# A change to a kernel

A Trainium2 kernel in raw Bass for eight cores. Each change is traced through the code before it is run; then its result is given, and at the end why.

## The inputs

From the reference program:

~~~python
kernel_name = 'mk_conv_seq_d4_conv_nchw16_3e5210'
~~~

The reference program's inputs, by name, type and shape, before any split over the cores:

~~~text
x: float32 [8, 16, 512, 512]
L0_conv_w1: float32 [16, 16, 3, 3]
L0_conv_b1: float32 [16]
L0_conv_w2: float32 [16, 16, 3, 3]
L0_conv_b2: float32 [16]
L1_conv_w1: float32 [16, 16, 3, 3]
L1_conv_b1: float32 [16]
L1_conv_w2: float32 [16, 16, 3, 3]
L1_conv_b2: float32 [16]
L2_conv_w1: float32 [16, 16, 3, 3]
L2_conv_b1: float32 [16]
L2_conv_w2: float32 [16, 16, 3, 3]
L2_conv_b2: float32 [16]
L3_conv_W1: float32 [1, 32]
L3_conv_b1: float32 [32]
L3_conv_W2: float32 [32, 16]
L3_conv_b2: float32 [16]
L3_conv_c: float32 []
L3_conv_L_multiplier: float32 []
L3_conv_init_L: float32 []
~~~

## The kernel

This version passes the check below.

~~~python
from contextlib import ExitStack
import numpy as np
import concourse.bass as bass
from concourse import mybir
ALU = mybir.AluOpType
ACT = mybir.ActivationFunctionType
F32 = mybir.dt.float32
CORES = 8
P = 128
IMAGES, CH, ROWS, COLS = 8, 16, 512, 512
Q = 32
HALF = 64
STEPS = 32
CONVS = 6
HIDDEN = 32
EPS = 1e-6
WIDTH = COLS + 2
PLANE = COLS // 2
TILES = 4
SHARED = (0, 2, 4)
TURNED = (0, 0, 1, 1, 0, 0, 1)
NEAR = (3, 3, 3, 2, 2, 3)
FAR = (5, 3, 4, 2, 5, 3)
SUMS = 3
PAIR_SUMS = 2
NEAR_SUMS = {0: 2, 2: 3, 4: 2}
LAG = 3.0
X_LAG = 1.3
def order():
    done, ended, jobs, now = [0] * CONVS, {}, [], 0.0
    while len(jobs) < CONVS * STEPS:
        best = None
        for c in range(CONVS):
            k, L = done[c], c + 1
            if k == STEPS or (c and done[c - 1] <= min(k + 1, STEPS - 1)):
                continue
            if L < CONVS and (k >= done[L] + NEAR[L] or k >= done[L] + FAR[L]):
                continue
            if L < CONVS and L % 2 == 0 and k >= done[L + 1] + FAR[L]:
                continue
            if c == 0 and k >= done[1] + FAR[0]:
                continue
            ready = ended[c - 1, min(k + 1, STEPS - 1)] + LAG if c else X_LAG * k
            if best is None or (max(ready, now), -c) < best[:2]:
                best = (max(ready, now), -c, c, k)
        start, _, c, k = best
        now = start + (0.83 if c in SHARED else 1.0) + (0.33 if c == CONVS - 1 else 0.0)
        ended[c, k] = now
        done[c] += 1
        jobs.append((c, k))
    return jobs
JOBS = order()
SHARED_TURNS = {job: n for n, job in enumerate(job for job in JOBS if job[0] in SHARED)}
WARMING = 4
REACH = 256 + 4 * (STEPS - 1) + 2
TABLE = REACH + COLS
SMALL = (("conv_bias", CONVS), ("w1", 1), ("b1", 1), ("out_bias", 1), ("scalars", 3))
LARGE = (("row_index", TILES * STEPS), ("w2", Q), ("distance", TABLE))
def parity(L, f):
    return (f + TURNED[L]) % 2
def seam(c, k, h, f):
    L, t = c + 1, parity(c + 1, f)
    if (h, f // 2) == (0, 0):
        first = 4 * k + 2 * t - 6 + L
        return first == -1 if L % 2 else first in (-2, 0)
    return L == CONVS and (h, f // 2, k, t) == (1, 1, STEPS - 1, 1)
def conv_kernel(nc, x, weights, small, large, out):
    with ExitStack() as ctx:
        def sb(name, shape, dt=F32):
            return ctx.enter_context(nc.sbuf_tensor(name, shape, dt))
        def sem(name):
            return ctx.enter_context(nc.semaphore(name))
        w_sb = [sb(f"w{c}", [P, 5 if c in SHARED else 3, 2, 2, Q]) for c in range(CONVS)]
        small_sb = sb("small_sb", [P, sum(n for _, n in SMALL)])
        large_sb = sb("large_sb", [P, sum(n for _, n in LARGE)])
        parts = {}
        for held, names in ((small_sb, SMALL), (large_sb, LARGE)):
            at = 0
            for name, n in names:
                parts[name] = held[:, at:at + n]
                at += n
        bias_sb, w1, b1, out_bias, scalars = (parts[n] for n, _ in SMALL)
        row_sb, w2, dist_sb = (parts[n] for n, _ in LARGE)
        nears = [sb(f"near{L}", [P, NEAR[L], 2, WIDTH]) for L in range(CONVS)]
        fars = [sb(f"far{L}", [P, FAR[L], 2, WIDTH]) for L in range(CONVS)]
        near_sums = {L: sb(f"near_sums{L}", [P, NEAR_SUMS[L], 2, PLANE]) for L in SHARED}
        far_sums = {L: sb(f"far_sums{L}", [P, PAIR_SUMS, 2, PLANE]) for L in SHARED}
        shared_sb = sb("shared_sb", [P, 2, 2, PLANE])
        hidden = sb("hidden", [P, TILES, COLS])
        magnitude = sb("magnitude", [P, 4])
        final_bias = sb("final_bias", [P, 1])
        kept = [None] + [nc.dram_tensor(f"kept{L}", (2, Q, 2, WIDTH), F32, kind="Internal").ap() for L in range(1, CONVS)]
        ps = ctx.enter_context(nc.psum_tensor("ps", [P, 8, COLS], F32))
        small_in, large_in = sem("small_in"), sem("large_in")
        weights_in = [sem(f"weights_in{c}") for c in range(CONVS)]
        x_near_in = [sem(f"x_near_in{i}") for i in range(NEAR[0])]
        x_far_in = [sem(f"x_far_in{i}") for i in range(FAR[0])]
        zeros_made, padded = sem("zeros_made"), sem("padded")
        prep_v, prep_a = sem("prep_v"), sem("prep_a")
        final_bias_made = sem("final_bias_made")
        hidden_made, hidden_read = sem("hidden_made"), sem("hidden_read")
        conv_done = [sem(f"conv_done{c}") for c in range(CONVS)]
        near_made = [None] + [sem(f"near_made{L}") for L in range(1, CONVS + 1)]
        far_made = [None] + [sem(f"far_made{L}") for L in range(1, CONVS)]
        next_in = [None] + [[sem(f"next_in{L}_{i}") for i in range(FAR[L])] for L in range(1, CONVS)]
        weights_made = {c: sem(f"weights_made{c}") for c in SHARED}
        near_sums_made = {c: sem(f"near_sums_made{c}") for c in SHARED}
        far_sums_made = {c: sem(f"far_sums_made{c}") for c in SHARED}
        shared_done, shared_read = sem("shared_done"), sem("shared_read")
        added = {c: sem(f"added{c}") for c in SHARED}
        kept_in = [None] + [sem(f"kept_in{L}") for L in range(1, CONVS)]
        out_stored = [sem(f"out_stored{i}") for i in range(FAR[4])]
        block = ctx.enter_context(nc.Block())
        def half(h):
            return slice(HALF * h, HALF * (h + 1))
        def quad(q):
            return slice(Q * q, Q * (q + 1))
        def near(L, k):
            return nears[L][:, k % NEAR[L], :, :]
        def far(L, k):
            return fars[L][:, k % FAR[L], :, :]
        def sums(j):
            at = 2 * (j % SUMS)
            return ps[:, at:at + 2, :]
        def next_done(L, k):
            return next_in[L][k % FAR[L]], 32 * (k // FAR[L] + 1)
        shared = ps[:, 2 * SUMS:2 * SUMS + 2, 0:PLANE]
        def by_parity(L, slot):
            if L in SHARED:
                return slot.rearrange("p s (o n) -> p s o n", o=2)[:, :, :, 0:PLANE]
            return slot[:, :, 1:COLS + 1].rearrange("p s (n o) -> p s o n", o=2)
        def sums_by_parity(j, c):
            if c in SHARED:
                return sums(j).rearrange("p s (o n) -> p s o n", o=2)
            return sums(j).rearrange("p s (n o) -> p s o n", o=2)
        @block.sync
        def _(sp):
            def hand_on(L, k):
                sp.wait_ge(far_made[L], k + 1)
                if k < STEPS - 1:
                    sp.wait_ge(near_made[L], k + 2)
                else:
                    sp.wait_ge(kept_in[L], 48 if L % 2 else 64)
                for i, q in enumerate((quad(TURNED[L]), quad(2 + TURNED[L]))):
                    src = near(L, k + 1)[q, :, :] if k < STEPS - 1 else kept[L][i]
                    sp.dma_start(far(L, k)[q, :, :], src).then_inc(next_in[L][k % FAR[L]], 16)
            def keep(L):
                src, dst = near(L, 0), kept[L]
                low, high = quad(TURNED[L]), quad(2 + TURNED[L])
                sp.wait_ge(near_made[L], 1)
                if L % 2 == 0:
                    for i, (q, other) in enumerate(((low, high), (high, low))):
                        sp.dma_start(dst[i, :, 0, :], src[q, 1, :]).then_inc(kept_in[L], 16)
                        sp.dma_start(dst[i, :, 1, :], src[other, 0, :]).then_inc(kept_in[L], 16)
                else:
                    sp.dma_start(dst[0], src[high, :, :]).then_inc(kept_in[L], 16)
                    sp.dma_start(dst[1, :, 0, :], src[low, 1, :]).then_inc(kept_in[L], 16)
                    sp.dma_start(dst[1, :, 1, :], src[low, 0, :]).then_inc(kept_in[L], 16)
            for k in range(3):
                sp.dma_start(near(0, k), x[k, 0]).then_inc(x_near_in[k], 16)
                sp.dma_start(far(0, k), x[k, 1]).then_inc(x_far_in[k], 16)
            sp.dma_start(w_sb[1][:, 0:3, :, :, :], weights[:, 1]).then_inc(weights_in[1], 16)
            sp.wait_ge(padded, 1)
            for c, k in JOBS:
                L = c + 1
                if L < CONVS and k == 0:
                    keep(L)
                if L < CONVS and k > 0:
                    hand_on(L, k - 1)
                if L < CONVS and k == STEPS - 1:
                    hand_on(L, k)
        @block.tensor
        def _(pe):
            def position(k, to):
                pe.wait_ge(hidden_made, k + 1)
                for f in range(TILES):
                    for h in range(2):
                        mm = pe.matmul(to[quad(f), h, :], w2[half(h), :], hidden[half(h), f, :],
                                       start=True, stop=False)
                mm.then_inc(hidden_read, 1)
            def wait_near(c, k):
                if c == 0:
                    pe.wait_ge(x_near_in[k % NEAR[0]], 16 * (k // NEAR[0] + 1))
                else:
                    pe.wait_ge(near_made[c], k + 1)
            def wait_far(c, k):
                if c == 0:
                    pe.wait_ge(x_far_in[k % FAR[0]], 16 * (k // FAR[0] + 1))
                else:
                    pe.wait_ge(*next_done(c, k))
            def wait_banks(j, c, k):
                if j >= SUMS:
                    before, at = JOBS[j - SUMS]
                    if before in SHARED:
                        pe.wait_ge(added[before], at + 1)
                    else:
                        pe.wait_ge(near_made[before + 1], at + 1)
                        if before % 2 == 0:
                            pe.wait_ge(far_made[before + 1], at + 1)
                if c in SHARED and SHARED_TURNS[c, k] > 0:
                    pe.wait_ge(shared_read, SHARED_TURNS[c, k])
            def columns(c):
                if c not in SHARED:
                    return [(i, i, 0, COLS, i == 0, i == 2) for i in range(3)]
                return [(0, PLANE, 0, PLANE, True, False), (3, PLANE + 1, 0, PLANE, False, True), None,
                        (4, 0, PLANE, PLANE, True, False), (2, 1, PLANE, PLANE, False, True)]
            def conv(j, c, k):
                to, L = sums(j), c + 1
                if k == 0:
                    pe.wait_ge(weights_in[c], 16)
                    if c in SHARED:
                        pe.wait_ge(weights_made[c], 1)
                wait_banks(j, c, k)
                if L == CONVS:
                    position(k, to)
                for n, step in enumerate(columns(c)):
                    for t in range(2):
                        if n == 0:
                            (wait_far if t else wait_near)(c, k)
                        if step is None:
                            pe.wait_ge(far_sums_made[c] if t else near_sums_made[c], k + 1)
                            src = far_sums[c][:, k % PAIR_SUMS, :, :] if t else near_sums[c][:, k % NEAR_SUMS[c], :, :]
                            i, first, at, count, start, stop = 1, 0, 0, PLANE, True, True
                        else:
                            src = far(c, k) if t else near(c, k)
                            i, first, at, count, start, stop = step
                        for f in range(TILES):
                            if parity(L, f) != t:
                                continue
                            for h in range(2):
                                end = 1 if seam(c, k, h, f) else 0
                                tile = shared[quad(f), h, :] if step is None else to[quad(f), h, at:at + count]
                                mm = pe.matmul(tile, w_sb[c][half(h), i, t, end, :],
                                               src[half(h), f // 2, first:first + count],
                                               start=start and L < CONVS, stop=stop)
                    if step is None:
                        mm.then_inc(shared_done, 1)
                mm.then_inc(conv_done[c], 1)
            pe.wait_ge(zeros_made, 1)
            for _ in range(WARMING):
                for f in range(TILES):
                    for h in range(2):
                        pe.matmul(ps[quad(f), 6 + h, :], hidden[half(h), 0, 0:Q], hidden[half(h), 0, :], start=True, stop=True)
            pe.wait_ge(padded, 1)
            for j, (c, k) in enumerate(JOBS):
                conv(j, c, k)
        @block.gpsimd
        def _(pool):
            def pair_sums(src, to):
                both = by_parity(0, src)
                return nc.gpsimd.tensor_tensor(to, both[:, :, 0, :], both[:, :, 1, :], ALU.add)
            def input_sums(k):
                if k >= NEAR_SUMS[0]:
                    pool.wait_ge(conv_done[0], k - NEAR_SUMS[0] + 1)
                pool.wait_ge(x_near_in[k % NEAR[0]], 16 * (k // NEAR[0] + 1))
                pair_sums(near(0, k), near_sums[0][:, k % NEAR_SUMS[0], :, :]).then_inc(near_sums_made[0], 1)
                pool.wait_ge(x_far_in[k % FAR[0]], 16 * (k // FAR[0] + 1))
                pair_sums(far(0, k), far_sums[0][:, k % PAIR_SUMS, :, :]).then_inc(far_sums_made[0], 1)
            def complete_sums(L, k):
                pool.wait_ge(*next_done(L, k))
                if k >= PAIR_SUMS:
                    pool.wait_ge(conv_done[L], k - PAIR_SUMS + 1)
                pair_sums(far(L, k), far_sums[L][:, k % PAIR_SUMS, :, :]).then_inc(far_sums_made[L], 1)
            for L in range(CONVS):
                at = slice(PLANE, WIDTH, PLANE + 1) if L in SHARED else slice(0, WIDTH, WIDTH - 1)
                if L > 0:
                    nc.gpsimd.memset(nears[L][:, :, :, at], 0.0)
                    last = nc.gpsimd.memset(fars[L][:, :, :, at], 0.0)
            last.then_inc(padded, 1)
            if 0 in SHARED:
                input_sums(0)
            for c, k in JOBS:
                L = c + 1
                if c == 0 and 0 in SHARED and k + 1 < STEPS:
                    input_sums(k + 1)
                if L in SHARED and k > 0:
                    complete_sums(L, k - 1)
                if L in SHARED and k == STEPS - 1:
                    complete_sums(L, k)
        @block.scalar
        def _(act):
            def prepare():
                act.wait_ge(prep_v, 5)
                nc.scalar.activation(dist_sb, dist_sb, ACT.Ln, bias=1.0).then_inc(prep_a, 1)
                nc.scalar.activation(row_sb, row_sb, ACT.Ln, bias=1.0).then_inc(prep_a, 1)
            def hidden_rows(k):
                if k == 0:
                    act.wait_ge(prep_v, 8)
                    act.wait_ge(prep_a, 2)
                else:
                    act.wait_ge(hidden_read, k)
                for f in range(TILES):
                    row = 256 * (f // 2) + 4 * k + 2 * parity(CONVS, f)
                    width = COLS if k == 0 else min(COLS, row + P + 2)
                    at, which = REACH - row, f * STEPS + k
                    made = nc.scalar.activation(hidden[:, f, 0:width], dist_sb[:, at:at + width], ACT.Relu,
                                                bias=b1, scale=row_sb[:, which:which + 1])
                made.then_inc(hidden_made, 1)
            def read_shared(c, k):
                n = SHARED_TURNS[c, k]
                act.wait_ge(shared_done, n + 1)
                if n >= 2:
                    before, at = list(SHARED_TURNS)[n - 2]
                    act.wait_ge(added[before], at + 1)
                nc.scalar.activation(shared_sb[:, n % 2, :, :], shared, ACT.Identity,
                                     bias=bias_sb[:, c:c + 1]).then_inc(shared_read, 1)
            def relu_level(j, c, k):
                L = c + 1
                to = near(L, k)[:, :, 1:COLS + 1]
                if c in SHARED:
                    read_shared(c, k)
                    act.wait_ge(added[c], k + 1)
                    nc.scalar.activation(to, to, ACT.Relu).then_inc(near_made[L], 1)
                    act.wait_ge(near_made[L], k + 1)
                else:
                    act.wait_ge(conv_done[c], k + 1)
                    if k >= NEAR[L]:
                        act.wait_ge(conv_done[L], k - NEAR[L] + 1)
                    if k == NEAR[L]:
                        act.wait_ge(kept_in[L], 48)
                    nc.scalar.activation(to, sums(j), ACT.Relu, bias=bias_sb[:, c:c + 1]).then_inc(near_made[L], 1)
                if k >= FAR[L]:
                    act.wait_ge(conv_done[L], k - FAR[L] + 1)
                if c in SHARED:
                    nc.scalar.activation(far(L, k)[:, :, 1:COLS + 1], to, ACT.Copy).then_inc(far_made[L], 1)
                else:
                    nc.scalar.activation(far(L, k)[:, :, 1:COLS + 1], sums(j), ACT.Relu,
                                         bias=bias_sb[:, c:c + 1]).then_inc(far_made[L], 1)
            def transfers(c, k):
                if c == 0 and k + NEAR[0] < STEPS:
                    act.wait_ge(conv_done[0], k + 1)
                    if 0 in SHARED:
                        act.wait_ge(near_sums_made[0], k + 1)
                    load_near(k + NEAR[0])
                if c == 0 and k < 2:
                    load_far(k + 3)
                    load_weights(k + 2)
                if c == 1 and k + FAR[0] < STEPS:
                    act.wait_ge(conv_done[0], k + 1)
                    act.wait_ge(near_made[2], k + 1)
                    if 0 in SHARED:
                        act.wait_ge(far_sums_made[0], k + 1)
                    load_far(k + FAR[0])
                if c == 1 and k == 1:
                    act.dma_start(large_sb[:, :], large).then_inc(large_in, 16)
                if c == 1 and 2 <= k < 4:
                    load_weights(k + 2)
                if c == 5:
                    act.wait_ge(near_made[6], k + 1)
                    act.dma_start(out[k], far(4, k)).then_inc(out_stored[k % FAR[4]], 16)
            def load_near(k):
                act.dma_start(near(0, k), x[k, 0]).then_inc(x_near_in[k % NEAR[0]], 16)
            def load_far(k):
                act.dma_start(far(0, k), x[k, 1]).then_inc(x_far_in[k % FAR[0]], 16)
            def load_weights(c):
                act.dma_start(w_sb[c][:, 0:3, :, :, :], weights[:, c]).then_inc(weights_in[c], 16)
            act.dma_start(w_sb[0][:, 0:3, :, :, :], weights[:, 0]).then_inc(weights_in[0], 16)
            act.dma_start(small_sb[:, :], small).then_inc(small_in, 16)
            act.wait_ge(zeros_made, 1)
            nc.scalar.activation(magnitude[:, 3:4], hidden[:, 0, 0:1], ACT.Ln, bias=1.0)
            act.wait_ge(small_in, 16)
            act.wait_ge(padded, 1)
            issued = 0
            for j, (c, k) in enumerate(JOBS):
                if c % 2 == 0:
                    relu_level(j, c, k)
                    for turn in JOBS[issued:j + 1]:
                        transfers(*turn)
                    issued = j + 1
                if c == 2 and k == 0:
                    prepare()
                if c == 4 and k == 0:
                    hidden_rows(0)
                if c == 5 and k + 1 < STEPS:
                    hidden_rows(k + 1)
            for turn in JOBS[issued:]:
                transfers(*turn)
            for i in range(FAR[4]):
                act.wait_ge(out_stored[i], 16 * ((STEPS - 1 - i) // FAR[4] + 1))
        @block.vector
        def _(dve):
            def prepare():
                dve.wait_ge(large_in, 16)
                product, abs_c, threshold = magnitude[:, 0:1], magnitude[:, 1:2], magnitude[:, 2:3]
                nc.vector.tensor_tensor(product, scalars[:, 1:2], scalars[:, 2:3], ALU.mult).then_inc(prep_v, 1)
                nc.vector.scalar_tensor_tensor(out=abs_c, in0=scalars[:, 0:1], scalar=-1.0, in1=scalars[:, 0:1],
                                               op0=ALU.mult, op1=ALU.max).then_inc(prep_v, 1)
                dve.wait_ge(prep_v, 2)
                nc.vector.scalar_tensor_tensor(out=threshold, in0=product, scalar=-1.0, in1=product,
                                               op0=ALU.mult, op1=ALU.max).then_inc(prep_v, 1)
                nc.vector.tensor_scalar(dist_sb, dist_sb, abs_c, None, ALU.mult).then_inc(prep_v, 1)
                dve.wait_ge(prep_v, 3)
                nc.vector.tensor_scalar(row_sb, row_sb, threshold, abs_c, ALU.max, ALU.mult).then_inc(prep_v, 1)
            def prepare_rows():
                dve.wait_ge(prep_a, 2)
                nc.vector.tensor_scalar(row_sb, row_sb, EPS, None, ALU.add).then_inc(prep_v, 1)
                dve.wait_ge(prep_v, 6)
                nc.vector.reciprocal(row_sb, row_sb).then_inc(prep_v, 1)
                dve.wait_ge(prep_v, 7)
                nc.vector.tensor_scalar(row_sb, row_sb, w1, None, ALU.mult).then_inc(prep_v, 1)
            def weight_sums(c):
                dve.wait_ge(weights_in[c], 16)
                a_b_c = w_sb[c].rearrange("p i t e n -> p i (t e n)")
                nc.vector.tensor_tensor(a_b_c[:, 3, :], a_b_c[:, 2, :], a_b_c[:, 1, :], ALU.subtract)
                nc.vector.tensor_tensor(a_b_c[:, 4, :], a_b_c[:, 0, :], a_b_c[:, 1, :],
                                        ALU.subtract).then_inc(weights_made[c], 1)
            def add_shared(j, c, k):
                L = c + 1
                dve.wait_ge(conv_done[c], k + 1)
                if k >= NEAR[L]:
                    dve.wait_ge(conv_done[L], k - NEAR[L] + 1)
                if k == NEAR[L]:
                    dve.wait_ge(kept_in[L], 48)
                dve.wait_ge(shared_read, SHARED_TURNS[c, k] + 1)
                both = shared_sb[:, SHARED_TURNS[c, k] % 2, :, :].unsqueeze(2).broadcast_to((P, 2, 2, PLANE))
                nc.vector.tensor_tensor(by_parity(L, near(L, k)), sums_by_parity(j, c), both,
                                        ALU.add).then_inc(added[c], 1)
            def residual_level(j, c, k):
                L = c + 1
                dve.wait_ge(conv_done[c], k + 1)
                if L == 2:
                    dve.wait_ge(x_far_in[k % FAR[0]], 16 * (k // FAR[0] + 1))
                else:
                    dve.wait_ge(*next_done(L - 2, k))
                if L < CONVS:
                    if k >= NEAR[L]:
                        dve.wait_ge(conv_done[L], k - NEAR[L] + 1)
                        dve.wait_ge(far_made[L], k - NEAR[L] + 1)
                    if k == NEAR[L]:
                        dve.wait_ge(kept_in[L], 64)
                else:
                    dve.wait_ge(conv_done[4], k + 1)
                old = by_parity(L - 2, far(L - 2, k))
                to = old if L == CONVS else by_parity(L, near(L, k))
                bias = final_bias[:, 0:1] if L == CONVS else bias_sb[:, c:c + 1]
                for strip in range(2):
                    part = nc.vector.scalar_tensor_tensor(
                        out=to[:, strip, :, :], in0=sums_by_parity(j, c)[:, strip, :, :], scalar=bias,
                        in1=old[:, strip, :, :], op0=ALU.add, op1=ALU.add)
                part.then_inc(near_made[L], 1)
                if L < CONVS:
                    if k >= FAR[L]:
                        dve.wait_ge(conv_done[L], k - FAR[L] + 1)
                        dve.wait_ge(near_made[L + 2], k - FAR[L] + 1)
                        if L == 4:
                            dve.wait_ge(out_stored[k % FAR[4]], 16 * (k // FAR[4]))
                    dve.wait_ge(near_made[L], k + 1)
                    nc.vector.tensor_copy(out=far(L, k)[:, :, 0:WIDTH - 1],
                                          in_=near(L, k)[:, :, 0:WIDTH - 1]).then_inc(far_made[L], 1)
                    if L in SHARED:
                        if k >= NEAR_SUMS[L]:
                            dve.wait_ge(conv_done[L], k - NEAR_SUMS[L] + 1)
                        both = by_parity(L, near(L, k))
                        nc.vector.tensor_tensor(near_sums[L][:, k % NEAR_SUMS[L], :, :], both[:, :, 0, :],
                                                both[:, :, 1, :], ALU.add).then_inc(near_sums_made[L], 1)
            nc.vector.memset(hidden[:, 0, :], 0.0).then_inc(zeros_made, 1)
            if 0 in SHARED:
                weight_sums(0)
            dve.wait_ge(small_in, 16)
            nc.vector.tensor_tensor(final_bias[:, :], bias_sb[:, 5:6], out_bias, ALU.add).then_inc(final_bias_made, 1)
            dve.wait_ge(padded, 1)
            dve.wait_ge(final_bias_made, 1)
            for j, (c, k) in enumerate(JOBS):
                if c % 2:
                    residual_level(j, c, k)
                elif c in SHARED:
                    add_shared(j, c, k)
                if c == 2 and k == 0:
                    prepare()
                if c == 3 and k == 0:
                    prepare_rows()
                if k == 0 and c + 1 in SHARED:
                    weight_sums(c + 1)
def tiles_of(w, c):
    w = np.transpose(w, (2, 3, 1, 0))
    L = c + 1
    pairs = np.zeros((2, 2, CH, 2, 2, 3, 2, CH), w.dtype)
    for shift in range(3):
        for pair, row_in, row_out, dy in ((0, 0, 0, 0), (0, 1, 0, 1), (0, 1, 1, 0),
                                          (1, 0, 0, 2), (1, 0, 1, 1), (1, 1, 1, 2)):
            pairs[pair, row_in, :, :, :, shift, row_out, :] = w[dy, shift][:, None, None, :]
    if L % 2:
        pairs[0, 1, :, :, 1, :, 1, :] = 0
        pairs[1, 0, :, :, 1, :, 0, :] = 0
    else:
        begins = (3 - L // 2) % 2
        pairs[0, 0, :, begins, 1, :, 0, :] = 0
        pairs[1, 1, :, 1 - begins, 1, :, 1, :] = 0
    quads = np.empty_like(pairs)
    for t in range(2):
        for pair in range(2):
            quads[(t + pair + TURNED[c]) % 2, :, :, t] = pairs[pair, :, :, t]
    return np.tile(quads.reshape(HALF, 2, 2, 3, Q).transpose(0, 3, 1, 2, 4), (2, 1, 1, 1, 1))
def kernel(**inputs):
    import concourse.bacc as bacc
    from concourse.bass_utils import run_bass_kernel_spmd
    a = {k: np.asarray(v) for k, v in inputs.items()}
    f32 = np.float32
    def placed(L):
        return np.arange(COLS) % 2 * (PLANE + 1) + np.arange(COLS) // 2 if L in SHARED else np.arange(COLS) + 1
    def tiled(v):
        def pairs(first):
            return np.roll(v, -first, 1).reshape(CH, 2, 2, STEPS, 2, 2, COLS).transpose(3, 1, 4, 5, 0, 2, 6)
        near = pairs(-6)
        far = np.array(near)
        far[:, :, 0] = pairs(-2)[:, :, 0]
        tiles = np.zeros((STEPS, 2, P, 2, WIDTH), v.dtype)
        for i, level in enumerate((near, far)):
            tiles[:, i, :, :, placed(0)] = level.reshape(STEPS, P, 2, COLS).transpose(3, 0, 1, 2)
        return tiles
    convs = [(a[f"L{n}_conv_w{i}"], a[f"L{n}_conv_b{i}"]) for n in range(3) for i in (1, 2)]
    w2 = np.zeros((2, 2, HIDDEN, 2, CH), f32)
    for e in range(2):
        w2[:, e, :, e, :] = a["L3_conv_W2"]
    group = P * np.arange(2)[:, None] + np.arange(2)
    distance = np.maximum(REACH + group.reshape(4, 1) - np.arange(TABLE), 0)
    f, k = np.arange(TILES)[:, None], np.arange(STEPS)
    rows = (256 * (f // 2) + 4 * k + 2 * parity(CONVS, f)).reshape(1, -1) + group.reshape(4, 1)
    constants = {
        "conv_bias": np.stack([np.tile(b, 8) for _, b in convs], 1),
        "w1": np.tile(a["L3_conv_W1"].reshape(HIDDEN), 4),
        "b1": np.tile(a["L3_conv_b1"], 4),
        "out_bias": np.tile(a["L3_conv_b2"], 8),
        "scalars": np.tile(np.stack([a["L3_conv_c"], a["L3_conv_L_multiplier"], a["L3_conv_init_L"]]), P),
        "row_index": np.repeat(rows.astype(f32), Q, 0),
        "w2": w2,
        "distance": np.repeat(distance.astype(f32), Q, 0),
    }
    shared = {
        "weights": np.stack([tiles_of(w, c) for c, (w, _) in enumerate(convs)], 1),
        "small": np.concatenate([constants[n].reshape(P, -1) for n, _ in SMALL], 1),
        "large": np.concatenate([constants[n].reshape(P, -1) for n, _ in LARGE], 1),
    }
    shared = {name: np.ascontiguousarray(v) for name, v in shared.items()}
    in_maps = [{"x": tiled(a["x"][n]), **shared} for n in range(CORES)]
    nc = bacc.Bacc("TRN2", target_bir_lowering=False, num_devices=1)
    aps = {name: nc.dram_tensor(name, v.shape, mybir.dt.from_np(v.dtype), kind="ExternalInput").ap()
           for name, v in in_maps[0].items()}
    out = nc.dram_tensor("out", (STEPS, P, 2, WIDTH), F32, kind="ExternalOutput").ap()
    conv_kernel(nc, out=out, **aps)
    results = run_bass_kernel_spmd(nc, in_maps, core_ids=list(range(CORES))).results
    images = [np.asarray(r["out"])[:, :, :, placed(4)].reshape(STEPS, 2, 2, 2, CH, 2, COLS)[:, :, ::-1 if TURNED[CONVS] else 1]
              .transpose(4, 1, 5, 0, 2, 3, 6).reshape(CH, ROWS, COLS) for r in results]
    return np.stack(images)
~~~

## The check

Each version is built for the chip and then run in the instruction-level simulator with its race detector on. The run must end, and the outputs must be finite and agree with the reference within bounds. A version can fail by a data race, a semaphore race, a deadlock, NaN or inf, wrong values, a read of memory that it has not written, or a refusal by the build. The simulator fills memory that was never written with NaN and refuses most reads of bytes that still belong to an earlier tile.

## Change 1, to the kernel above

~~~diff
--- before.py
+++ after.py
@@ -17,15 +17,15 @@
 WIDTH = COLS + 2
 PLANE = COLS // 2
 TILES = 4
-SHARED = (0, 2, 4)
+SHARED = (2, 4)
 TURNED = (0, 0, 1, 1, 0, 0, 1)
-NEAR = (3, 3, 3, 2, 2, 3)
-FAR = (5, 3, 4, 2, 5, 3)
+NEAR = (3, 3, 2, 3, 2, 3)
+FAR = (6, 3, 4, 2, 4, 3)
 SUMS = 3
 PAIR_SUMS = 2
-NEAR_SUMS = {0: 2, 2: 3, 4: 2}
-LAG = 3.0
-X_LAG = 1.3
+NEAR_SUMS = {2: 3, 4: 3}
+LAG = (2.5, 2.5, 3.5, 3.0, 3.5)
+X_LAG = 1.0
 def order():
     done, ended, jobs, now = [0] * CONVS, {}, [], 0.0
     while len(jobs) < CONVS * STEPS:
@@ -40,7 +40,7 @@
                 continue
             if c == 0 and k >= done[1] + FAR[0]:
                 continue
-            ready = ended[c - 1, min(k + 1, STEPS - 1)] + LAG if c else X_LAG * k
+            ready = ended[c - 1, min(k + 1, STEPS - 1)] + LAG[c - 1] if c else X_LAG * k
             if best is None or (max(ready, now), -c) < best[:2]:
                 best = (max(ready, now), -c, c, k)
         start, _, c, k = best
@@ -50,6 +50,8 @@
         jobs.append((c, k))
     return jobs
 JOBS = order()
+def by_pool(j, L):
+    return L % 2 == 1 or j < 40 or j >= 160
 SHARED_TURNS = {job: n for n, job in enumerate(job for job in JOBS if job[0] in SHARED)}
 WARMING = 4
 REACH = 256 + 4 * (STEPS - 1) + 2
@@ -161,11 +163,11 @@
                 sp.dma_start(far(0, k), x[k, 1]).then_inc(x_far_in[k], 16)
             sp.dma_start(w_sb[1][:, 0:3, :, :, :], weights[:, 1]).then_inc(weights_in[1], 16)
             sp.wait_ge(padded, 1)
-            for c, k in JOBS:
+            for j, (c, k) in enumerate(JOBS):
                 L = c + 1
                 if L < CONVS and k == 0:
                     keep(L)
-                if L < CONVS and k > 0:
+                if L < CONVS and k > 0 and not by_pool(j, L):
                     hand_on(L, k - 1)
                 if L < CONVS and k == STEPS - 1:
                     hand_on(L, k)
@@ -246,37 +248,59 @@
                 conv(j, c, k)
         @block.gpsimd
         def _(pool):
-            def pair_sums(src, to):
-                both = by_parity(0, src)
+            def pair_sums(L, src, to):
+                both = by_parity(L, src)
                 return nc.gpsimd.tensor_tensor(to, both[:, :, 0, :], both[:, :, 1, :], ALU.add)
-            def input_sums(k):
+            def input_sums(k, quads_before):
+                if quads_before is not None:
+                    pool.wait_ge(*quads_before)
                 if k >= NEAR_SUMS[0]:
                     pool.wait_ge(conv_done[0], k - NEAR_SUMS[0] + 1)
                 pool.wait_ge(x_near_in[k % NEAR[0]], 16 * (k // NEAR[0] + 1))
-                pair_sums(near(0, k), near_sums[0][:, k % NEAR_SUMS[0], :, :]).then_inc(near_sums_made[0], 1)
+                pair_sums(0, near(0, k), near_sums[0][:, k % NEAR_SUMS[0], :, :]).then_inc(near_sums_made[0], 1)
+                if k >= PAIR_SUMS:
+                    pool.wait_ge(conv_done[0], k - PAIR_SUMS + 1)
                 pool.wait_ge(x_far_in[k % FAR[0]], 16 * (k // FAR[0] + 1))
-                pair_sums(far(0, k), far_sums[0][:, k % PAIR_SUMS, :, :]).then_inc(far_sums_made[0], 1)
-            def complete_sums(L, k):
+                pair_sums(0, far(0, k), far_sums[0][:, k % PAIR_SUMS, :, :]).then_inc(far_sums_made[0], 1)
+            def hand_on(L, k, sums_before):
+                pool.wait_ge(far_made[L], k + 1)
+                pool.wait_ge(near_made[L], k + 2)
+                if sums_before is not None:
+                    pool.wait_ge(*sums_before)
+                for q in (quad(TURNED[L]), quad(2 + TURNED[L])):
+                    nc.gpsimd.tensor_copy(out=far(L, k)[q, :, :], in_=near(L, k + 1)[q, :, :]).then_inc(
+                        next_in[L][k % FAR[L]], 16)
+            def complete_sums(L, k, quads_before):
+                if quads_before is not None:
+                    pool.wait_ge(*quads_before)
                 pool.wait_ge(*next_done(L, k))
                 if k >= PAIR_SUMS:
                     pool.wait_ge(conv_done[L], k - PAIR_SUMS + 1)
-                pair_sums(far(L, k), far_sums[L][:, k % PAIR_SUMS, :, :]).then_inc(far_sums_made[L], 1)
+                pair_sums(L, far(L, k), far_sums[L][:, k % PAIR_SUMS, :, :]).then_inc(far_sums_made[L], 1)
             for L in range(CONVS):
                 at = slice(PLANE, WIDTH, PLANE + 1) if L in SHARED else slice(0, WIDTH, WIDTH - 1)
                 if L > 0:
                     nc.gpsimd.memset(nears[L][:, :, :, at], 0.0)
                     last = nc.gpsimd.memset(fars[L][:, :, :, at], 0.0)
             last.then_inc(padded, 1)
+            pool.wait_ge(padded, 1)
+            quads_before = sums_before = None
             if 0 in SHARED:
-                input_sums(0)
-            for c, k in JOBS:
+                input_sums(0, None)
+            for j, (c, k) in enumerate(JOBS):
                 L = c + 1
                 if c == 0 and 0 in SHARED and k + 1 < STEPS:
-                    input_sums(k + 1)
+                    input_sums(k + 1, quads_before)
+                    sums_before = far_sums_made[0], k + 2
+                if L < CONVS and k > 0 and by_pool(j, L):
+                    hand_on(L, k - 1, sums_before)
+                    quads_before = next_done(L, k - 1)
                 if L in SHARED and k > 0:
-                    complete_sums(L, k - 1)
+                    complete_sums(L, k - 1, quads_before)
+                    sums_before = far_sums_made[L], k
                 if L in SHARED and k == STEPS - 1:
-                    complete_sums(L, k)
+                    complete_sums(L, k, None)
+                    sums_before = far_sums_made[L], k + 1
         @block.scalar
         def _(act):
             def prepare():
@@ -332,8 +356,9 @@
                     if 0 in SHARED:
                         act.wait_ge(near_sums_made[0], k + 1)
                     load_near(k + NEAR[0])
+                if c == 0 and k + 3 < FAR[0]:
+                    load_far(k + 3)
                 if c == 0 and k < 2:
-                    load_far(k + 3)
                     load_weights(k + 2)
                 if c == 1 and k + FAR[0] < STEPS:
                     act.wait_ge(conv_done[0], k + 1)
~~~

### Trace

1. The hunks in order.
 - Constants: `SHARED` loses 0. `NEAR` becomes (3,3,2,3,2,3) and `FAR` (6,3,4,2,4,3). `NEAR_SUMS` is {2:3, 4:3}, `LAG` is a tuple of five, `X_LAG` is 1.0.
 - `order()` indexes `LAG[c - 1]`.
 - `by_pool(j, L)` is new.
 - SP: the ordinary `hand_on(L, k-1)` runs only when `by_pool` is false; the last `hand_on(L, 31)` stays.
 - Pool: `pair_sums` takes L. `input_sums` gains waits. A new `hand_on` copies two quadrants from `near` to `far` and increments `next_in` by 16 each. `quads_before` and `sums_before` waits are added, with a wait on `padded`.
 - ACT: `load_far(k+3)` now runs while `k + 3 < FAR[0]`.

2. Does level 0 still have one layout everywhere? `placed(0)` now gives columns 1..512, and host pads are zero. `columns(0)` gives shifts 0, 1, 2 with 512 columns, reading 0..513. `w_sb[0]` has three shift slots, filled by `weights[:, 0]`. In residual L=2, `by_parity(0, far(0,k))` takes even/odd columns from 1, `sums_by_parity(j, 1)` is the same plain split, and `by_parity(2, near)` is the split-plane layout. All three have shape P,2,2,256. The layouts agree.

3. Who evacuates conv 0? `relu_level` takes the non-shared branch: ACT reads `sums(j)` for near and again for far. PE's `wait_banks` for `before == 0` now waits on `near_made[1]` and `far_made[1]`, so bank reuse after three jobs follows both reads. `start` is true at i=0 and each (f,h) belongs to one t, with h=0 and h=1 in different banks. No accumulation group is reopened.

4. Input ring of six. SP loads far 0,1,2; ACT loads 3,4,5 at k=0,1,2 of c=0. Then at (1,k) it loads k+6 after `conv_done[0] >= k+1` and `near_made[2] >= k+1`. Slot 0 gets k=6 after both readers of far(0,0). Could ACT sit in relu (0,k+6) before issuing it? Conv 0 may lead conv 1 by at most `NEAR[1]` = 3, so (0,k+6) comes well after. That suspicion fails.

5. Near ring of two for L=2. Writing near(2,2) waits `conv_done[2] >= 1`, `far_made[2] >= 1` and `kept_in[2] >= 64`. Readers of near(2,0) are conv (2,0), the DVE far copy, DVE near_sums (which conv (2,0) awaited), and the four keep DMAs. In the middle, near(2,12) overwrites near(2,10); hand_on(2,9) read that slot, and conv (2,9) waited for its `next_in`. `conv_done[2] >= 11` includes it. L=4 is the same.

6. New Pool `hand_on`. It writes far(L,k) on two quadrants after `far_made[L] >= k+1`, from near(L,k+1) after `near_made[L] >= k+2`. Source and destination start in the same quadrant, both in SBUF, fp32, shape 32,2,514, legal for GpSimd. Pad columns come from Pool's memsets, and `padded` is now awaited. near(L,k+1+NEAR) waits `conv_done[L] >= k+2`, which includes conv (L,k), which waited on `next_done(L,k)`. It is ordered.

7. Readers of the copied quadrants. PE's conv waits `next_done`. Residuals L=4 and L=6 wait `next_done(2,k)` and `next_done(4,k)`. `complete_sums` also waits it. The Trainium skill's GPSIMD engine reference says consecutive Pool instructions are no barrier between cores; here the completion semaphore is awaited, and the cores keep their own partitions.

8. Semaphore arithmetic. Slot s of `next_in[L]` receives 16+16 for each use, from Pool or from SP. Could two producers overlap? For L=2, k=8 follows k=4 on slot 0: far(2,8) waits `conv_done[2] >= 5`, so conv (2,4) already met value 64 before `far_made[2]` permits the next increment. The last use, k=31, is SP's and follows k=27 by the same chain; threshold 32·8 = 256. The retained `quads_before` waits name values already due to Pool itself, and by the same chain a later increment cannot falsely meet them.

9. Is an increment of 16 by a compute instruction allowed, on a semaphore that DMAs use too? The Trainium skill's quick reference gives compute increments as 1, and its DMA page advises a dedicated semaphore that is zero at first DMA use. The chip counts, and each full 32 means both halves landed; the two producer kinds are never in flight together on one slot. The printed lines give no refusal, but some doubt stays here.

10. Are the hand-ons complete? `by_pool` splits (j,L) exactly: SP takes the complement, Pool the rest, for k>0. k=30 is issued at job k=31 by one of them, and k=31 by SP alone. Odd L: Pool throughout, then SP last. Each k is once.

11. Does Pool block? At (c,k) it waits for near k+1 of L, made from that very job, and far k made by the previous trip. `complete_sums(L,k-1)` waits `conv_done[L] >= k-2`; `order()` with NEAR=2 requires `done[L] >= k-1` already. For L=3, FAR=2: far(3,k) needs conv (3,k-2), whose handover Pool issued at job (2,k-1). All waits point to earlier jobs. In `order()`, the two-trip lead that consumers need fits NEAR=2 and FAR=2, so a candidate always exists.

12. FAR[4] drops to 4. DVE at (3,m+4) waits for the store of out[m], which ACT issues only after the next even job following (5,m). If that even job were shared and came after (3,m+4), its `added` would sit behind DVE: a cycle. Does that order occur? (3,m+4) needs (4,m+2) first. After (4,m+1), (5,m) is ready in 3.5, while (4,m+2) needs (3,m+3), at least 1.0, plus 3.0, unless (3,m+3) already ran; but (3,m+3) itself needs `done[4] >= m+2`, so it follows. Hence (5,m) precedes (4,m+2), ties favour larger c, and (4,m+2) always lies between. The store is issued there.

13. Sums. far_sums slots wait `conv_done[L]` two trips back. near_sums for L=4 now has three slots, and DVE waits `k-2`. The last `complete_sums(L,31,None)` waits on SP's `next_done`. The `0 in SHARED` branches never run, so no absent key is touched. Ring slots stay 16 and 22 in total, and sums and weights shrink, so space falls.

14. Weighing: no data access is left unordered and no cycle is found. The riskiest new access is Pool's write into far(L,k), closed by `pool.wait_ge(far_made[L], k + 1)` before and `next_done` at every reader. The remaining risk is the mixed use of `next_in` by copies of increment 16 and DMAs. The forecast is a pass.

Verdict before the run: it passes the check (chance of passing: 77 in 100).

### Result

The version passed the check. It also gave the right result on a Trainium2 chip.

## Why change 1 passed

A near version failed with a data race:

~~~text
RaceCondition: Serialization hazard (Pool instruction with Q7 core 4 reading SBUF partitions 64-79 then Pool instruction with Q7 core 0 reading SBUF partitions 64-79): the earlier instruction is Pool instruction #22 and engine Pool is only synchronized with Pool instructions through #20 when the current instruction issues; two Q7 cores both reading, or both writing, the same 16 SBUF partitions at the same time can corrupt data and hang the Pool engine (seen on trn2 hardware). Make the Pool engine wait for the earlier instruction's completion before it issues the current one.
Earlier instruction:
[cut]
~~~

From that version to this one (the hunks that bear on the fault; 5 others are left out):

~~~diff
--- before.py
+++ after.py
@@ -251,27 +249,33 @@
         @block.gpsimd
         def _(pool):
-            def pair_sums(src, to):
-                both = by_parity(0, src)
+            def pair_sums(L, src, to):
+                both = by_parity(L, src)
                 return nc.gpsimd.tensor_tensor(to, both[:, :, 0, :], both[:, :, 1, :], ALU.add)
-            def input_sums(k):
+            def input_sums(k, quads_before):
+                if quads_before is not None:
+                    pool.wait_ge(*quads_before)
                 if k >= NEAR_SUMS[0]:
                     pool.wait_ge(conv_done[0], k - NEAR_SUMS[0] + 1)
                 pool.wait_ge(x_near_in[k % NEAR[0]], 16 * (k // NEAR[0] + 1))
-                pair_sums(near(0, k), near_sums[0][:, k % NEAR_SUMS[0], :, :]).then_inc(near_sums_made[0], 1)
+                pair_sums(0, near(0, k), near_sums[0][:, k % NEAR_SUMS[0], :, :]).then_inc(near_sums_made[0], 1)
                 if k >= PAIR_SUMS:
                     pool.wait_ge(conv_done[0], k - PAIR_SUMS + 1)
                 pool.wait_ge(x_far_in[k % FAR[0]], 16 * (k // FAR[0] + 1))
-                pair_sums(far(0, k), far_sums[0][:, k % PAIR_SUMS, :, :]).then_inc(far_sums_made[0], 1)
-            def hand_on(L, k):
+                pair_sums(0, far(0, k), far_sums[0][:, k % PAIR_SUMS, :, :]).then_inc(far_sums_made[0], 1)
+            def hand_on(L, k, sums_before):
                 pool.wait_ge(far_made[L], k + 1)
                 pool.wait_ge(near_made[L], k + 2)
+                if sums_before is not None:
+                    pool.wait_ge(*sums_before)
                 for q in (quad(TURNED[L]), quad(2 + TURNED[L])):
                     nc.gpsimd.tensor_copy(out=far(L, k)[q, :, :], in_=near(L, k + 1)[q, :, :]).then_inc(
                         next_in[L][k % FAR[L]], 16)
-            def complete_sums(L, k):
+            def complete_sums(L, k, quads_before):
+                if quads_before is not None:
+                    pool.wait_ge(*quads_before)
                 pool.wait_ge(*next_done(L, k))
                 if k >= PAIR_SUMS:
                     pool.wait_ge(conv_done[L], k - PAIR_SUMS + 1)
-                pair_sums(far(L, k), far_sums[L][:, k % PAIR_SUMS, :, :]).then_inc(far_sums_made[L], 1)
+                pair_sums(L, far(L, k), far_sums[L][:, k % PAIR_SUMS, :, :]).then_inc(far_sums_made[L], 1)
             for L in range(CONVS):
                 at = slice(PLANE, WIDTH, PLANE + 1) if L in SHARED else slice(0, WIDTH, WIDTH - 1)
@@ -281,16 +285,21 @@
             last.then_inc(padded, 1)
             pool.wait_ge(padded, 1)
+            quads_before = sums_before = None
             if 0 in SHARED:
-                input_sums(0)
+                input_sums(0, None)
             for j, (c, k) in enumerate(JOBS):
                 L = c + 1
                 if c == 0 and 0 in SHARED and k + 1 < STEPS:
-                    input_sums(k + 1)
+                    input_sums(k + 1, quads_before)
+                    sums_before = far_sums_made[0], k + 2
                 if L < CONVS and k > 0 and by_pool(j, L):
-                    hand_on(L, k - 1)
+                    hand_on(L, k - 1, sums_before)
+                    quads_before = next_done(L, k - 1)
                 if L in SHARED and k > 0:
-                    complete_sums(L, k - 1)
+                    complete_sums(L, k - 1, quads_before)
+                    sums_before = far_sums_made[L], k
                 if L in SHARED and k == STEPS - 1:
-                    complete_sums(L, k)
+                    complete_sums(L, k, None)
+                    sums_before = far_sums_made[L], k + 1
         @block.scalar
         def _(act):
~~~

The riskiest place is Pool's change between two operand ranges. `pair_sums` covers 128 partitions from 0, so core 4 serves 64-79. The new `tensor_copy` on `quad(2 + TURNED[L])` starts at partition 64 for L = 1, 4 and 5, so core 0 serves the same 64-79. The message gives the rule: two Q7 cores must not read, or write, the same 16 partitions at once. Pool must therefore await the earlier instruction. The count of cores from the start partition is the settled fact.

The near version's `hand_on` waited only for `far_made` and `near_made`. Its message has core 4 reading 64-79 first, then core 0. Among the printed Pool instructions only a `pair_sums` add followed by a copy from start 64 fits.

This version adds `pool.wait_ge(*sums_before)`. `far_sums_made[L]` reaches k after `complete_sums(L, k - 1)`, the value recorded. In the other direction `pool.wait_ge(*quads_before)` awaits both copies of the last hand-on. That matters where SP hands on an even L, because `next_done(L, k)` then need not cover another level's latest Pool copies. Against this hazard copies need no wait among themselves: each partition they touch always falls to the same core. The memsets are closed by `pool.wait_ge(padded, 1)`.

The trace in hindsight. The forecast was right, but the trace did not close the deciding risk. Step 7 is false: "the cores keep their own partitions". Partitions 64-79 belong to core 4 in `pair_sums` and to core 0 in a copy that starts at 64. Step 8 then used the `quads_before` waits only for semaphore arithmetic, and no step tested `sums_before`. Step 14 named the write into far(L,k) as the riskiest access and so missed this one. The recounts in steps 5, 8, 12 and 13 hold: `conv_done[2] >= 11`, threshold 256, (5,m) before (4,m+2), and 16 and 22 slots. The pass and the right result on the chip settle step 9's doubt about increments of 16 by copies on a semaphore that DMAs also use.

To carry over. When Pool work on 32-partition slices is added beside Pool work on all 128 partitions, count each operand's Q7 cores from its own start partition. At each switch between the two kinds, check for a wait on the earlier one's completion, even where their data are unrelated.
